# A change to a kernel

A Trainium2 kernel in Tile for eight cores. Each change is traced through the code before it is run; then its result is given, and at the end why.

## The inputs

From the reference program:

~~~python
kernel_name = 'mk_conv_preact_d1_conv_nchw256_336103'
~~~

The reference program's inputs, by name, type and shape, before any split over the cores:

~~~text
x: bfloat16 [32, 256, 56, 56]
L0_conv_qk_w: bfloat16 [512, 256]
L0_conv_v_w: bfloat16 [256, 256]
~~~

## The kernel

This version passes the check below.

~~~python
import concourse.bass as bass
from concourse import mybir
from concourse.libnrt import PhysicalAddress, get_dma_mask_from_physical
from concourse.masks import make_identity
from concourse.replica_groups import logical_to_physical_core_id
BF = mybir.dt.bfloat16
F32 = mybir.dt.float32
AF = mybir.ActivationFunctionType
OP = mybir.AluOpType
POOL = mybir.EngineType.Pool
NIMG = 4
HW = 3136
EPS = 1e-5
SCALE = 64 ** (-0.5)
def input_shard_spec():
    return {}
class Main:
    def __init__(self, tc, ins, outs):
        self.tc, self.nc = tc, tc.nc
        self.x, self.wqk, self.wv = ins["x"], ins["L0_conv_qk_w"], ins["L0_conv_v_w"]
        self.out = outs[0]
    def pools(self, es):
        tc = self.tc
        e = es.enter_context
        self.cst = e(tc.sbuf_pool(name="cst", bufs=1))
        self.xp = e(tc.sbuf_pool(name="xp", bufs=2))
        self.up = e(tc.sbuf_pool(name="up", bufs=2))
        self.vp = e(tc.sbuf_pool(name="vp", bufs=3))
        self.np_ = e(tc.sbuf_pool(name="natp", bufs=4))
        self.pp = e(tc.sbuf_pool(name="pp", bufs=9))
        self.sp = e(tc.sbuf_pool(name="sp", bufs=2))
        self.ps_s = e(tc.psum_pool(name="ps_s", bufs=1))
        self.ps_ro = e(tc.psum_pool(name="ps_ro", bufs=2))
        self.ps_pv = e(tc.psum_pool(name="ps_pv", bufs=2))
        self.dram = e(tc.tile_pool(name="dram", bufs=1, space=bass.MemoryType.DRAM))
    def consts(self):
        nc, cst = self.nc, self.cst
        self.ident = cst.tile([128, 128], BF, name="ident")
        make_identity(nc, self.ident[:])
        self.G = cst.tile([128, 128], F32, name="G")
        nc.vector.memset(self.G[:], 0.125)
        g3 = self.G[:].rearrange("p (g e) -> p g e", e=8)
        nc.gpsimd.affine_select(
            out=g3, in_=g3, compare_op=OP.is_ge, fill=0.0, base=0,
            pattern=[[-8, 16], [0, 8]], channel_multiplier=1,
        )
        nc.gpsimd.affine_select(
            out=g3, in_=g3, compare_op=OP.is_ge, fill=0.0, base=7,
            pattern=[[8, 16], [0, 8]], channel_multiplier=-1,
        )
        self.nhalf = cst.tile([128, 2], F32, name="nhalf")
        nc.vector.memset(self.nhalf[:], -0.5)
        self.Z = cst.tile([128, 80], BF, name="Z")
        nc.vector.memset(self.Z[:], 0.0)
        nc.vector.memset(self.Z[:, 15:16], 1.0)
        self.Z0 = cst.tile([128, 64], BF, name="Z0")
        nc.vector.memset(self.Z0[:], 0.0)
        nc.vector.memset(self.Z0[:, 0:1], 1.0)
        nc.vector.memset(self.Z0[:, 16:64], 1.0)
        self.B = cst.tile([128, 16, 64], BF, name="B")
        nc.vector.tensor_tensor(
            out=self.B[:],
            in0=self.ident[:, 0:16].unsqueeze(2).to_broadcast([128, 16, 64]),
            in1=self.ident[:, 64:80].unsqueeze(2).to_broadcast([128, 16, 64]),
            op=OP.add,
        )
    def weights(self):
        nc, cst = self.nc, self.cst
        raw = cst.tile([128, 6, 256], BF, name="wraw")
        nc.scalar.dma_start(out=raw[:, 0:4, :], in_=self.wqk.rearrange("(b p) c -> p b c", p=128))
        nc.scalar.dma_start(out=raw[:, 4:6, :], in_=self.wv.rearrange("(b p) c -> p b c", p=128))
        self.WT = cst.tile([128, 2, 768], BF, name="WT")
        for ct in range(2):
            for b in range(6):
                ps = self.ps_pv.tile([128, 1024], BF, name="pv")
                nc.tensor.transpose(ps[:, 0:128], raw[:, b, ct * 128:(ct + 1) * 128], self.ident[:])
                nc.scalar.copy(self.WT[:, ct, b * 128:(b + 1) * 128], ps[:, 0:128])
    def load(self, n):
        nc = self.nc
        xt = self.xp.tile([128, 2, HW], BF, name="xt")
        src = self.x[bass.ds(self.pid * NIMG + n, 1)].rearrange("o (t p) h w -> p (o t) (h w)", p=128)
        for ct in range(2):
            nc.sync.dma_start(out=xt[:, ct, :], in_=src[:, ct, :])
        return xt
    def norm_steps(self, xt, img):
        nc, sp = self.nc, self.sp
        bn = sp.tile([128, 2, 7, 6], F32, name="bn")
        mv = sp.tile([128, 2, 2], F32, name="mv")
        def stat(ct, a):
            nc.vector.bn_stats(bn[:, ct, a, :], xt[:, ct, a * 448:(a + 1) * 448])
        def finish():
            for ct in range(2):
                nc.vector.bn_aggr(mv[:, ct, :], bn[:, ct].rearrange("p a s -> p (a s)"))
            sq = sp.tile([128, 2, 1], F32, name="sq")
            nc.vector.tensor_tensor(out=sq[:], in0=mv[:, :, 0:1], in1=mv[:, :, 0:1], op=OP.mult)
            nc.vector.tensor_tensor(out=mv[:, :, 1:2], in0=mv[:, :, 1:2], in1=sq[:], op=OP.add)
            gp = self.ps_pv.tile([128, 512], F32, name="pv")
            nc.tensor.matmul(gp[:, 0:4], self.G[:], mv[:].rearrange("p a s -> p (a s)"), start=True, stop=True)
            gm = sp.tile([128, 2, 2], F32, name="gm")
            nc.vector.tensor_copy(gm[:].rearrange("p a s -> p (a s)"), gp[:, 0:4])
            var = sp.tile([128, 2, 1], F32, name="var")
            nc.vector.tensor_tensor(out=var[:], in0=gm[:, :, 0:1], in1=gm[:, :, 0:1], op=OP.mult)
            nc.vector.scalar_tensor_tensor(
                out=var[:], in0=gm[:, :, 1:2], scalar=EPS, in1=var[:], op0=OP.add, op1=OP.subtract
            )
            rs = sp.tile([128, 2, 1], F32, name="rs")
            nc.gpsimd.tensor_tensor(out=rs[:], in0=var[:], in1=self.nhalf[:].unsqueeze(2), op=OP.pow)
            nb = sp.tile([128, 2, 1], F32, name="nb")
            nc.vector.scalar_tensor_tensor(
                out=nb[:], in0=gm[:, :, 0:1], scalar=-1.0, in1=rs[:], op0=OP.mult, op1=OP.mult
            )
            img["xn"] = xn = self.xp.tile([128, 2, HW], BF, name="xn")
            for ct in range(2):
                nc.vector.tensor_scalar(
                    out=xn[:, ct, :], in0=xt[:, ct, :], scalar1=rs[:, ct, :], scalar2=nb[:, ct, :],
                    op0=OP.mult, op1=OP.add,
                )
        return [lambda ct=ct, a=a: stat(ct, a) for ct in range(2) for a in range(7)] + [finish]
    def proj_steps(self, u, img, order):
        nc, up = self.nc, self.up
        t = u["t"]
        for nm in ("q", "kr", "kc"):
            u[nm] = up.tile([128, HW], BF, name=nm)
        for nm in ("vr", "vc"):
            u[nm] = up.tile([128, HW + 16], BF, name=nm)
            nc.gpsimd.memset(u[nm][:, HW:HW + 16], 0.0)
        def step(which, a):
            ob = {"q": t, "k": 2 + t, "v": 4 + t}[which]
            ps = self.ps_pv.tile([128, 512], F32, name="pv")
            for ct in range(2):
                nc.tensor.matmul(
                    ps[:, 0:448], self.WT[:, ct, ob * 128:(ob + 1) * 128],
                    img["xn"][:, ct, a * 448:(a + 1) * 448], start=(ct == 0), stop=(ct == 1),
                )
            rem = lambda z: z[:, 0:HW].rearrange("p (i j a b) -> p a i j b", i=8, j=8, a=7)[:, a]
            def close(z, s):
                z5 = z[:, 0:HW].rearrange("p (i j a b) -> p i a j b", i=8, j=8, a=7)
                s4 = s.rearrange("p (r j b) -> p r j b", r=8, j=8)
                return (
                    (z5[:, a, a:7], s4[:, 0:7 - a]),
                    (z5[:, a + 1, 0:a + 1], s4[:, 7 - a:8]),
                )
            if which == "k":
                nc.scalar.activation(rem(u["kr"]), ps[:, 0:448].rearrange("p (i b j) -> p i j b", i=8, b=7), AF.Copy)
                for d, s in close(u["kc"], ps[:, 0:448]):
                    nc.scalar.activation(d, s, AF.Copy)
                return
            if which == "q":
                nc.scalar.activation(u["q"][:, a * 448:(a + 1) * 448], ps[:, 0:448], AF.Copy)
                return
            nat = self.np_.tile([128, 448], BF, name="nat")
            dst = nat[:]
            nc.scalar.activation(dst, ps[:, 0:448], AF.Relu)
            nc.gpsimd.tensor_copy(rem(u["vr"]), dst.rearrange("p (i b j) -> p i j b", i=8, b=7))
            for d, s in close(u["vc"], dst):
                nc.gpsimd.tensor_copy(d, s)
        return [lambda w=w, a=a: step(w, a) for w, a in order]
    def windows(self, u, kind, w):
        r, j = w
        o = (r * 8 + j) * 49
        x = "rc"[kind]
        k, v = u["k" + x][:, o:o + 49], u["v" + x][:, o:o + 64]
        if kind == 0:
            q = u["q"][:].rearrange("p (a i b j) -> p i j a b", a=7, i=8, b=7)[:, r, j]
        else:
            q = u["q"][:].rearrange("p (i a j b) -> p i j a b", i=8, a=7, j=8)[:, r, j]
        return q, k, v
    def vt_step(self, u, kind, b):
        nc = self.nc
        vt = self.vp.tile([128, 2, 8, 64], BF, name="vt")
        for h in range(2):
            ps = self.ps_pv.tile([128, 1024], BF, name="pv")
            for j in range(8):
                for c in range(2):
                    v = self.windows(u, kind, (2 * b + c, j))[2]
                    nc.tensor.transpose(
                        ps[64 * c:64 * c + 64, j * 64:(j + 1) * 64], v[64 * h:64 * h + 64],
                        self.ident[64 * h:64 * h + 64, 64 * h:64 * h + 64],
                    )
            dst = vt[:, h].rearrange("p j d -> p (j d)")
            if h == 0:
                nc.vector.tensor_copy(dst, ps[:, 0:512])
            else:
                nc.scalar.activation(dst, ps[:, 0:512], AF.Copy)
        u["vt", kind, b] = vt
    def s_step(self, u, kind, b):
        nc = self.nc
        S = self.S
        for j in range(8):
            for h in range(2):
                for c in range(2):
                    q, k, _ = self.windows(u, kind, (2 * b + c, j))
                    nc.tensor.matmul(
                        S[64 * c:64 * c + 49, h, j * 49:(j + 1) * 49], k[64 * h:64 * h + 64],
                        q[64 * h:64 * h + 64], start=True, stop=True, skip_group_check=True,
                    )
        P = self.pp.tile([128, 2, 392], BF, name="P")
        nc.scalar.activation(P[0:113], S[0:113, :, 0:392], AF.Exp, scale=SCALE)
        u["P", kind, b] = P
    def den_step(self, u, kind):
        nc = self.nc
        D = self.ps_ro.tile([128, 2, 512], F32, name="ro")
        for b in range(4):
            P = u["P", kind, b]
            for qt in range(4):
                i = qt * 4 + b
                for r in range(2):
                    for h in range(2):
                        first = b == 0 and qt == 0
                        sel = self.Z0[64 * r:64 * r + 49, :] if first else self.Z[64 * r:64 * r + 49, 15 - i:79 - i]
                        nc.tensor.matmul(
                            D[64 * h:64 * h + 64, r, 0:98], sel, P[64 * r:64 * r + 49, h, qt * 98:(qt + 1) * 98],
                            start=first, stop=(b == 3 and qt == 3),
                        )
        rec = self.sp.tile([128, 2, 98], BF, name="rec")
        nc.vector.reciprocal(rec[:], D[:, :, 0:98])
        u["rec", kind] = rec
    def rb_step(self, u, kind, b):
        nc = self.nc
        rec, P = u["rec", kind], u["P", kind, b]
        rb = self.ps_ro.tile([128, 2, 512], F32, name="ro")
        for qt in range(4):
            i = qt * 4 + b
            for h in range(2):
                for c in range(2):
                    nc.tensor.matmul(
                        rb[64 * c:64 * c + 64, h, qt * 98:(qt + 1) * 98], self.B[64 * h:64 * h + 64, i, :],
                        rec[64 * h:64 * h + 64, c, :], start=True, stop=True, skip_group_check=True,
                    )
        nc.vector.tensor_tensor(out=P[0:113], in0=P[0:113], in1=rb[0:113, :, 0:392], op=OP.mult)
    def av_step(self, u, kind, b):
        nc = self.nc
        P, vt = u["P", kind, b], u["vt", kind, b]
        o = self.ps_ro.tile([128, 2, 512], F32, name="ro")
        for j in range(8):
            for c in range(2):
                for h in range(2):
                    oc = o[64 * h:64 * h + 64, c, 0:392]
                    if kind == 0:
                        oc = oc.rearrange("p (a b j) -> p j a b", a=7, b=7)[:, j]
                    else:
                        oc = oc.rearrange("p (a j b) -> p j a b", a=7, j=8)[:, j]
                    nc.tensor.matmul(
                        oc, vt[64 * c:64 * c + 49, h, j, :], P[64 * c:64 * c + 49, h, j * 49:(j + 1) * 49],
                        start=True, stop=True, skip_group_check=True,
                    )
        first = kind == u["kinds"][0]
        src = u["xt"][:, u["t"], :] if first else u["tr"][:]
        dst = u["tr"][:] if first else u["to"][:]
        if kind == 0:
            v = "p (a i w) -> p i a w"
            src, dst = (z.rearrange(v, a=7, i=8)[:, 2 * b:2 * b + 2] for z in (src, dst))
            o3 = o[:, :, 0:392].rearrange("p c (a w) -> p c a w", a=7)
        else:
            src, dst = (z[:, 784 * b:784 * b + 784].rearrange("p (c f) -> p c f", c=2) for z in (src, dst))
            o3 = o[:, :, 0:392]
        nc.vector.tensor_tensor(out=dst, in0=o3, in1=src, op=OP.add)
    def send(self, u):
        nc, tc = self.nc, self.tc
        n, t = u["n"], u["t"]
        to = u["to"]
        land = self.land
        cc, sem = self.cc, self.cc.sems[n * 2 + t]
        for arm in tc.SwitchCoreId([POOL], n=128):
            r = arm.logical % 8
            l0 = arm.logical - r
            p0 = logical_to_physical_core_id(l0)
            pa = PhysicalAddress.from_phys(p0)
            if r == 0:
                if n == 0 and t == 0:
                    cc.wait_entry_barrier(synchronizes=[land[0, 0][:]])
                tot = sum(
                    bin(get_dma_mask_from_physical(logical_to_physical_core_id(l0 + s), p0)).count("1")
                    for s in range(1, 8)
                )
                cc.wait_inc(sem, tot, acquire=[land[n, t][:]])
            else:
                cc.remote_dma(
                    land[n, t][r - 1], to[:], remote_sem=sem, pid=pa.pnc, routing_id=pa.rid,
                    dma_engine_mask=get_dma_mask_from_physical(arm.pa.phys, p0),
                )
        with tc.If(self.pid == 0):
            src = land[n, t]
            nc.sync.dma_start(
                out=self.out[n, t * 128:(t + 1) * 128].rearrange("p h w -> p (h w)"), in_=to[:]
            )
            for s in range(1, 8):
                nc.sync.dma_start(
                    out=self.out[s * NIMG + n, t * 128:(t + 1) * 128].rearrange("p h w -> p (h w)"), in_=src[s - 1]
                )
    def run(self):
        from contextlib import ExitStack
        nc, tc = self.nc, self.tc
        with ExitStack() as es:
            es.enter_context(nc.allow_low_precision(reason="bf16 reciprocals of fp32 sums"))
            self.pools(es)
            self.pid = nc.sync.partition_id()
            self.S = self.ps_s.tile([128, 2, 512], F32, name="S")
            nc.vector.memset(self.S[:], 0.0)
            self.consts()
            self.land = {}
            for n in range(NIMG):
                for t in range(2):
                    self.land[n, t] = self.dram.tile([7, 128, HW], BF, name=f"land{n}{t}", addr_space="Local")
            self.cc = es.enter_context(tc.collective(
                replica_groups=[list(range(8))], shared_outs=[z[:] for z in self.land.values()], sems=8
            ))
            with tc.manual_schedule(engines={
                mybir.EngineType.PE, mybir.EngineType.Activation, mybir.EngineType.DVE, POOL
            }):
                self.body()
    def body(self):
        imgs = [{} for _ in range(NIMG)]
        imgs[0]["xt"] = self.load(0)
        self.weights()
        for s in self.norm_steps(imgs[0]["xt"], imgs[0]):
            s()
        units = [dict(n=n, t=t, kinds=(0, 1)) for n in range(NIMG) for t in range(2)]
        units[0]["kinds"] = (1, 0)
        by_chunk = [(w, a) for a in range(7) for w in ("k", "q", "v")]
        by_kind = [(w, a) for w in ("k", "q", "v") for a in range(7)]
        todo = self.proj_steps(units[0], imgs[0], by_chunk)
        for s in todo[0:6]:
            s()
        todo = todo[6:]
        stats = []
        batches = [(u, k, b) for u in units for k in u["kinds"] for b in range(4)]
        N = len(batches)
        for g in range(N + 7):
            if g < N:
                u, k, b = batches[g]
                it, ui = g % 8, g // 8
                n, t = u["n"], u["t"]
                if it == 0:
                    u["xt"] = imgs[n]["xt"]
                    u["tr"] = self.up.tile([128, HW], BF, name="tr")
                    u["to"] = self.up.tile([128, HW], BF, name="to")
                    if t == 0 and n + 1 < NIMG:
                        imgs[n + 1]["xt"] = self.load(n + 1)
                        stats = self.norm_steps(imgs[n + 1]["xt"], imgs[n + 1])
                    if ui > 0 and ui + 1 < len(units):
                        todo = self.proj_steps(units[ui + 1], imgs[units[ui + 1]["n"]], by_kind)
                if ui == 0 and it == 3:
                    todo = self.proj_steps(units[1], imgs[0], by_kind)
                self.s_step(u, k, b)
                cnt = (6, 6, 3, 4, 4, 4, 4, 5)[it] if ui == 0 else (3, 3, 3, 3, 3, 2, 2, 2)[it]
                for s in todo[0:cnt]:
                    s()
                todo = todo[cnt:]
            if g % 4 == 0 and g > 0 and g <= N:
                u, k, _ = batches[g - 1]
                self.den_step(u, k)
            if 0 <= g - 5 < N:
                self.rb_step(*batches[g - 5])
            if 0 <= g - 6 < N:
                u, k, b = batches[g - 6]
                self.av_step(u, k, b)
                if (g - 6) % 8 == 7:
                    self.send(u)
            if 0 <= g - 5 < N:
                self.vt_step(*batches[g - 5])
            if g < N and t == 0 and it >= 2:
                m = 3 if it < 7 else 1
                for s in stats[0:m]:
                    s()
                stats = stats[m:]
def kernel(tc, ins, outs):
    Main(tc, ins, outs).run()
~~~

## The check

Each version is built for the chip and then run in the instruction-level simulator with its race detector on. The run must end, and the outputs must be finite and agree with the reference within bounds. A version can fail by a data race, a semaphore race, a deadlock, NaN or inf, wrong values, a read of memory that it has not written, or a refusal by the build. The simulator fills memory that was never written with NaN and refuses most reads of bytes that still belong to an earlier tile. Tile gives a tile its slot at its first write; tiles of one tag take their slots in the order in which the code first writes them, while other ready work may be reordered; a deadlock over slots is found when the kernel is built.

## Change 1, to the kernel above

~~~diff
--- before.py
+++ after.py
@@ -82,18 +82,21 @@
         for ct in range(2):
             nc.sync.dma_start(out=xt[:, ct, :], in_=src[:, ct, :])
         return xt
-    def norm_steps(self, xt, img):
+    def norm_steps(self, xt, img, split=False):
         nc, sp = self.nc, self.sp
         bn = sp.tile([128, 2, 7, 6], F32, name="bn")
         mv = sp.tile([128, 2, 2], F32, name="mv")
         def stat(ct, a):
             nc.vector.bn_stats(bn[:, ct, a, :], xt[:, ct, a * 448:(a + 1) * 448])
         def finish():
-            for ct in range(2):
+            nbn = 1 if split else 2
+            for ct in range(nbn):
                 nc.vector.bn_aggr(mv[:, ct, :], bn[:, ct].rearrange("p a s -> p (a s)"))
             sq = sp.tile([128, 2, 1], F32, name="sq")
-            nc.vector.tensor_tensor(out=sq[:], in0=mv[:, :, 0:1], in1=mv[:, :, 0:1], op=OP.mult)
-            nc.vector.tensor_tensor(out=mv[:, :, 1:2], in0=mv[:, :, 1:2], in1=sq[:], op=OP.add)
+            nc.vector.tensor_tensor(out=sq[:, 0:nbn], in0=mv[:, 0:nbn, 0:1], in1=mv[:, 0:nbn, 0:1], op=OP.mult)
+            nc.vector.tensor_tensor(out=mv[:, 0:nbn, 1:2], in0=mv[:, 0:nbn, 1:2], in1=sq[:, 0:nbn], op=OP.add)
+            if split:
+                nc.vector.tensor_scalar(out=mv[:, 1, :], in0=sums[:], scalar1=1.0 / HW, scalar2=None, op0=OP.mult)
             gp = self.ps_pv.tile([128, 512], F32, name="pv")
             nc.tensor.matmul(gp[:, 0:4], self.G[:], mv[:].rearrange("p a s -> p (a s)"), start=True, stop=True)
             gm = sp.tile([128, 2, 2], F32, name="gm")
@@ -115,7 +118,12 @@
                     out=xn[:, ct, :], in0=xt[:, ct, :], scalar1=rs[:, ct, :], scalar2=nb[:, ct, :],
                     op0=OP.mult, op1=OP.add,
                 )
-        return [lambda ct=ct, a=a: stat(ct, a) for ct in range(2) for a in range(7)] + [finish]
+        if split:
+            sums = sp.tile([128, 2], F32, name="sums")
+            junk = self.xp.tile([128, 2, HW], BF, name="xn")
+            nc.scalar.activation(junk[:, 0, :], xt[:, 1, :], AF.Copy, accum_out=sums[:, 0:1])
+            nc.scalar.activation(junk[:, 1, :], xt[:, 1, :], AF.Square, accum_out=sums[:, 1:2])
+        return [lambda ct=ct, a=a: stat(ct, a) for ct in range(1 if split else 2) for a in range(7)] + [finish]
     def proj_steps(self, u, img, order):
         nc, up = self.nc, self.up
         t = u["t"]
@@ -140,7 +148,7 @@
                     (z5[:, a, a:7], s4[:, 0:7 - a]),
                     (z5[:, a + 1, 0:a + 1], s4[:, 7 - a:8]),
                 )
-            if which == "k":
+            if which == "k" and a in (3, 6):
                 nc.scalar.activation(rem(u["kr"]), ps[:, 0:448].rearrange("p (i b j) -> p i j b", i=8, b=7), AF.Copy)
                 for d, s in close(u["kc"], ps[:, 0:448]):
                     nc.scalar.activation(d, s, AF.Copy)
@@ -150,9 +158,9 @@
                 return
             nat = self.np_.tile([128, 448], BF, name="nat")
             dst = nat[:]
-            nc.scalar.activation(dst, ps[:, 0:448], AF.Relu)
-            nc.gpsimd.tensor_copy(rem(u["vr"]), dst.rearrange("p (i b j) -> p i j b", i=8, b=7))
-            for d, s in close(u["vc"], dst):
+            nc.scalar.activation(dst, ps[:, 0:448], AF.Relu if which == "v" else AF.Copy)
+            nc.gpsimd.tensor_copy(rem(u[which + "r"]), dst.rearrange("p (i b j) -> p i j b", i=8, b=7))
+            for d, s in close(u[which + "c"], dst):
                 nc.gpsimd.tensor_copy(d, s)
         return [lambda w=w, a=a: step(w, a) for w, a in order]
     def windows(self, u, kind, w):
@@ -167,22 +175,19 @@
         return q, k, v
     def vt_step(self, u, kind, b):
         nc = self.nc
-        vt = self.vp.tile([128, 2, 8, 64], BF, name="vt")
+        u["vt", kind, b] = vt = self.vp.tile([128, 2, 8, 64], BF, name="vt")
+        ps = self.ps_ro.tile([128, 2, 1024], BF, name="ro")
         for h in range(2):
-            ps = self.ps_pv.tile([128, 1024], BF, name="pv")
             for j in range(8):
                 for c in range(2):
                     v = self.windows(u, kind, (2 * b + c, j))[2]
                     nc.tensor.transpose(
-                        ps[64 * c:64 * c + 64, j * 64:(j + 1) * 64], v[64 * h:64 * h + 64],
+                        ps[64 * c:64 * c + 64, h, j * 64:(j + 1) * 64], v[64 * h:64 * h + 64],
                         self.ident[64 * h:64 * h + 64, 64 * h:64 * h + 64],
                     )
-            dst = vt[:, h].rearrange("p j d -> p (j d)")
-            if h == 0:
-                nc.vector.tensor_copy(dst, ps[:, 0:512])
-            else:
-                nc.scalar.activation(dst, ps[:, 0:512], AF.Copy)
-        u["vt", kind, b] = vt
+        f = "p j d -> p (j d)"
+        nc.vector.tensor_copy(vt[:, 0].rearrange(f), ps[:, 0, 0:512])
+        return lambda: nc.scalar.activation(vt[:, 1].rearrange(f), ps[:, 1, 0:512], AF.Copy)
     def s_step(self, u, kind, b):
         nc = self.nc
         S = self.S
@@ -212,8 +217,10 @@
                             D[64 * h:64 * h + 64, r, 0:98], sel, P[64 * r:64 * r + 49, h, qt * 98:(qt + 1) * 98],
                             start=first, stop=(b == 3 and qt == 3),
                         )
+        ln = self.sp.tile([128, 2, 98], F32, name="ln")
+        nc.scalar.activation(ln[:], D[:, :, 0:98], AF.Ln)
         rec = self.sp.tile([128, 2, 98], BF, name="rec")
-        nc.vector.reciprocal(rec[:], D[:, :, 0:98])
+        nc.scalar.activation(rec[:], ln[:], AF.Exp, scale=-1.0)
         u["rec", kind] = rec
     def rb_step(self, u, kind, b):
         nc = self.nc
@@ -297,6 +304,7 @@
             self.pid = nc.sync.partition_id()
             self.S = self.ps_s.tile([128, 2, 512], F32, name="S")
             nc.vector.memset(self.S[:], 0.0)
+            nc.scalar.preload_act_table_set("natural_log_exp_and_others")
             self.consts()
             self.land = {}
             for n in range(NIMG):
@@ -313,7 +321,7 @@
         imgs = [{} for _ in range(NIMG)]
         imgs[0]["xt"] = self.load(0)
         self.weights()
-        for s in self.norm_steps(imgs[0]["xt"], imgs[0]):
+        for s in self.norm_steps(imgs[0]["xt"], imgs[0], True):
             s()
         units = [dict(n=n, t=t, kinds=(0, 1)) for n in range(NIMG) for t in range(2)]
         units[0]["kinds"] = (1, 0)
@@ -344,21 +352,24 @@
                     todo = self.proj_steps(units[1], imgs[0], by_kind)
                 self.s_step(u, k, b)
                 cnt = (6, 6, 3, 4, 4, 4, 4, 5)[it] if ui == 0 else (3, 3, 3, 3, 3, 2, 2, 2)[it]
-                for s in todo[0:cnt]:
-                    s()
-                todo = todo[cnt:]
-            if g % 4 == 0 and g > 0 and g <= N:
-                u, k, _ = batches[g - 1]
-                self.den_step(u, k)
+            if g % 4 == 0 and 0 < g <= N:
+                self.den_step(*batches[g - 1][0:2])
+            rest = self.vt_step(*batches[g - 5]) if 0 <= g - 5 < N else None
+            steps = todo[0:cnt] if g < N else []
+            todo = todo[cnt:]
+            for s in steps[0:1]:
+                s()
+            if rest:
+                rest()
+            for s in steps[1:]:
+                s()
             if 0 <= g - 5 < N:
                 self.rb_step(*batches[g - 5])
             if 0 <= g - 6 < N:
-                u, k, b = batches[g - 6]
-                self.av_step(u, k, b)
+                u6, k6, b6 = batches[g - 6]
+                self.av_step(u6, k6, b6)
                 if (g - 6) % 8 == 7:
-                    self.send(u)
-            if 0 <= g - 5 < N:
-                self.vt_step(*batches[g - 5])
+                    self.send(u6)
             if g < N and t == 0 and it >= 2:
                 m = 3 if it < 7 else 1
                 for s in stats[0:m]:
~~~

### Trace

1. The diff, hunk by hunk:
   - `norm_steps(..., split)`: for image 0 the second channel tile gets its sums from two ScalarE `accum_out` passes. New tiles are `sums` (pool sp) and `junk` under tag "xn" (pool xp, 2 slots).
   - `proj_steps`: k chunks other than a=3 and a=6 now go PSUM → ScalarE → `nat` (tag "nat", 4 slots) → two kinds of GpSimd copies into kr and kc.
   - `vt_step`: its PSUM tile moves from "pv" to "ro", [128,2,1024] BF. The second half's ScalarE copy is returned as a lambda.
   - `den_step`: the reciprocal becomes Ln then Exp(-ln), through a new sp tile `ln`.
   - `run`: a table preload. `body`: `split=True` for image 0, and a new order of s, den, vt, first step, rest, other steps, rb, av.

2. Split norm. `finish` closes over `sums`, which is bound before `finish` is called. `mv[:, 1, :]` is [128,2], as is `sums`. Scaling by 1/HW gives the mean and E[x²], matching what row 0 holds after `sq` is added. With `nbn` = 1 only `bn[:, 0]` is read, and only that is written. `junk` takes one "xn" slot, image 0's xn the other, and image 1's xn the slot that junk leaves. No unwritten byte is read.

3. PSUM sizes. The vt tile is 2×1024×2 B = 4 KiB, two banks, the same as D, rb and o. S 2 + ro 2×2 + pv 2×1 = 8 banks. Half h lies in its own bank, so the row tiles h=0 and h=1 write different banks. The Trainium skill's PSUM page warns of two row tiles sharing a bank; the index `h` in `ps[..., h, ...]` keeps them apart.

4. Slots of "ro" at an ordinary trip: vt, rb, av in code order; with a denominator: D, vt, rb, av. Could `rest()` come too late for the slot? It is called before `rb_step`, and only "pv" work stands between. Av, two allocations after vt, needs just that copy. No cycle arises there.

5. Ln/Exp. Are all of D's rows positive? `Z0` has ones in columns 0 and 16..63, and rows 1..15 receive their sum through `Z[..., 15 - i:79 - i]`. Every row is a sum of exponentials, so Ln is finite. rec is still written in full.

6. Moved reads. vt for batch g-5 now precedes the steps of trip g. Unit 0's 21 steps end at trip 2 (6+6+6+3), and its first vt is at trip 5. Unit 1's end at trip 7 (4+4+4+4+5), first vt at trip 13. `vt(g-6)` and its `rest` were issued one trip before `av_step` needs them.

7. k through GpSimd: names. `which + "r"` gives "kr", `which + "c"` gives "kc"; q returns earlier. GpSimd reads SBUF `nat`, never PSUM, so the operand is legal. The remaining question is what stands ahead of those copies on the GpSimd queue, since `manual_schedule` lists POOL, Activation and PE, whose instructions therefore keep the written order.

8. `proj_steps` itself, before any step, issues `nc.gpsimd.memset(u[nm][:, HW:HW + 16], 0.0)` for vr and vc. That is the first write of those tiles, so it needs their slots. Pool `up` has 2 slots per tag. Unit 0's vr holds one and unit 1's (memset at g=3) the other. Unit 2's `proj_steps` runs at g=8 (ui=1, it=0), so its vr memset waits for unit 0's vr to be released.

9. When is that? Unit 0 has kinds (1, 0), so kind 0, which reads vr, is batches 4..7. `vt_step` on batch 7 runs at g=12. The GpSimd queue, from g=8, therefore stands at the vr memset until PE has done the transposes of g=12.

10. In the old code only v steps used `nat` and GpSimd. With `by_kind`, v begins at step 14, in trip it=4, i.e. g=12; four nat slots covered it. Now k begins at once, with counts 3,3,3,3,3,2,2,2:
    - g=8: k a=0,1,2 take three nat slots; their GpSimd copies queue behind the memset.
    - g=9: a=3 goes directly from ScalarE; a=4 takes the fourth slot; a=5 needs a fifth. The oldest nat is released only by the a=0 copies, which are behind the memset.
    Unit 1's nats do not change this: their copies precede the memset and can finish.

11. So ScalarE halts at g=9 on `nc.scalar.activation(dst, ps[:, 0:448], ...)` for a=5. Can PE still reach the transposes of g=12? At g=10 `s_step` may write S, because Exp of g=9 came before the block. But Exp of g=10 is behind the block. `s_step` at g=11 overwrites S and must wait for that Exp. Earlier still, "pv" has two slots: a=5's tile is unread, a=6 takes the other, and q a=0 at g=10 needs a=5's slot. PE stops in g=10.

12. The cycle: GpSimd memset of vr (unit 2) → PE transposes at g=12 → ScalarE work behind nat for k a=5 → GpSimd copies of k a=0 → behind the memset. Could ScalarE or GpSimd pass the blocked instruction? The Trainium skill's TensorE page gives ScalarE as strict FIFO and GpSimd as FIFO per core, and the manual order keeps the code's sequence. PE's window only pulls weight loads ahead. Nothing breaks the ring.

13. Other places: the `send` branch is unchanged; new SBUF tiles are about 1.6 KiB for `ln` plus a few bytes. The table preload's builder code is not printed.

14. Weighing: numerics, banks and names close. The slot ring over vr, nat and S/pv is certain on every schedule that keeps the written order, and a slot deadlock shows when the kernel is built. The forecast is a deadlock first met with unit 2's projection at trips 8 to 10.

Verdict before the run: it deadlocks (chance of passing: 5 in 100).

### Result

The version deadlocked.

~~~text
concourse.bass_interp.DeadlockException: Deadlock detected!
Tile xt_2551 (needed by I-2552, InstDMACopy from kernel.py::83) is waiting for a slot of tag 'xt' (without tag= or offset=, a tile's tag is its name) of pool 'xp' (bufs=2); all of that tag's slots are held by xt_164, xt_288.
Tile vr_1141 (needed by I-1142, InstMemset from kernel.py::134) is waiting for a slot of tag 'vr' (without tag= or offset=, a tile's tag is its name) of pool 'up' (bufs=2); all of that tag's slots are held by vr_242, vr_497.
Tile nat_1447 (needed by I-1448, InstActivation from kernel.py::161) is waiting for a slot of tag 'nat' (without tag= or offset=, a tile's tag is its name) of pool 'natp' (bufs=4); all of that tag's slots are held by nat_1286, nat_1295, nat_1303, nat_1439.
Tile pv_1580 (needed by I-1581, InstMatmult from kernel.py::139) is waiting for a slot of tag 'pv' (without tag= or offset=, a tile's tag is its name) of pool 'ps_pv' (bufs=2); all of that tag's slots are held by pv_1444, pv_1573.
If the tiles on a line above must be live at the same time, raise bufs= for their tag or give some of them another tag.
Core 0, ins I-1144, InstMemset from kernel.py::134 deadlocked waiting for instruction I-1142, InstMemset from kernel.py::134 to start in instruction I-1144
Core 0, ins I-1288, InstTensorCopy from kernel.py::162 deadlocked waiting for instruction I-1144, InstMemset from kernel.py::134 to start in instruction I-1288
Core 0, ins I-1289, InstTensorCopy from kernel.py::164 deadlocked waiting for instruction I-1288, InstTensorCopy from kernel.py::162 to start in instruction I-1289
Core 0, ins I-1290, InstTensorCopy from kernel.py::164 deadlocked waiting for instruction I-1289, InstTensorCopy from kernel.py::164 to start in instruction I-1290
Core 0, ins I-1297, InstTensorCopy from kernel.py::162 deadlocked waiting for instruction I-1290, InstTensorCopy from kernel.py::164 to start in instruction I-1297
[cut]
~~~

## Trying a fix

Step 12 found it: memset I-1142 waits for vr_1141's slot (vr_242, vr_497 hold both); copies I-1288 to I-1297 queue behind it through I-1144, starving nat_1447, then pv_1580. Deferring both memsets until the first v step puts them after the needed transposes.

~~~diff
--- before.py
+++ after.py
@@ -132,5 +132,4 @@
         for nm in ("vr", "vc"):
             u[nm] = up.tile([128, HW + 16], BF, name=nm)
-            nc.gpsimd.memset(u[nm][:, HW:HW + 16], 0.0)
         def step(which, a):
             ob = {"q": t, "k": 2 + t, "v": 4 + t}[which]
@@ -157,4 +156,7 @@
                 nc.scalar.activation(u["q"][:, a * 448:(a + 1) * 448], ps[:, 0:448], AF.Copy)
                 return
+            if which == "v" and a == 0:
+                for nm in ("vr", "vc"):
+                    nc.gpsimd.memset(u[nm][:, HW:HW + 16], 0.0)
             nat = self.np_.tile([128, 448], BF, name="nat")
             dst = nat[:]
~~~

For unit 2, v a=0 is step 14, in g=12, after vt_step has issued batch 7's last reads of unit 0's vr. For unit 3 it is in g=20, after batch 15's reads of vc. The k copies no longer queue behind those waits. The tails are still zeroed before any window reads them, and space is unchanged. The remaining risk is a hidden fault in the Ln/Exp path, the split sums or the collective order, none of which this run reached in full. Chance of passing: 88 in 100.

The patched version passed the check.

The pass confirms the cure: both memsets now follow the needed transposes in written order. The patch gives up only their early issue; every change 1 hunk stays. The check also accepts the Ln/Exp path, split sums and preload, though no run tested them alone, and the patched version was not run on a chip. The printed code shows no other such memset to mend.

## Why change 1 failed

A tile's first write waits for its slot, and on an engine listed in `manual_schedule` later work in the written order waits behind it. The rule is in the printed check, the manual order of the code and the message.

The kernel before change 1 had the early memset too. Its k went straight from ScalarE, and the GpSimd copies of unit 2 began with v at g=12, which the four nat slots covered.

On a chip. The build stops while the instructions are being ordered, so no program exists and nothing reaches a chip.

The trace in hindsight. The forecast of the trace was right, and by the true cause. Steps 8 to 11 decided it, and the message and the passing repair bear them out.

One false step: step 4, "needs just that copy". Av reuses vt's ro slot, so it needs the ScalarE copy and also `nc.vector.tensor_copy(vt[:, 0].rearrange(f), ...)`. Its claim that only pv work stands between is loose too: the step called before `rest()` can also take a nat slot, as k chunk 0 does at g=8. The closure still holds.

Steps 7 and 12 rest on `manual_schedule` keeping written order, whose code is not printed; the message's chain of GpSimd instructions supports it. The failing run did not settle the numerics and preload, since it stopped first; the patched version keeps both and passed the check.

To carry over. When a change gives more work to an in-order engine, find any first write on that queue that waits for a slot, and count how many staging tiles fill before the instruction that frees that slot is issued.
